# Earlier start for the last set: strided transposes into PSUM, last job's mid-norm on the vector engine, early gathers, and a retuned tail order

A Trainium2 kernel in raw Bass, reviewed for correctness before it was run.

## The reference

~~~python
import numpy as np
import jax
import jax.numpy as jnp
def _softmax(x, axis=-1):
    return jax.nn.softmax(x, axis=axis)
def _gelu(x):
    return jax.nn.gelu(x, approximate=True)
def _silu(x):
    return jax.nn.silu(x)
def _sigmoid(x):
    return jax.nn.sigmoid(x)
def _layernorm(x, axis=-1, eps=1e-05):
    m = jnp.mean(x, axis=axis, keepdims=True)
    v = jnp.var(x, axis=axis, keepdims=True)
    return (x - m) / jnp.sqrt(v + eps)
def _scatter_add(tgt, idx, src, axis=0):
    return tgt.at[idx].add(src)
def _segment_sum(src, seg, n):
    return jax.ops.segment_sum(src, seg, n)
kernel_name = 'mk_macaron_d1_jaxref_r8_e9f776'
def setup_inputs(seed: int=0):
    np.random.seed(seed)
    _w = jnp.asarray
    def _L0_attn_setup():
        import jax, jax.numpy as jnp
        import numpy as np
        DILATION_RATE = 4
        SEGMENT_SIZE = 64
        key = jax.random.key(seed)
        x = jax.random.normal(key, (4, 1024, 128), dtype=jnp.float32)
        return {'x': x}
    _L0_attn_in = _L0_attn_setup()
    def _L0_ffn_setup():
        import jax, jax.numpy as jnp
        import numpy as np
        B, S, D, H, E, K, F = (1, 128, 128, 16, 8, 2, 512)
        def layernorm(x, g, b, eps=1e-05):
            m = x.mean(-1, keepdims=True)
            v = ((x - m) ** 2).mean(-1, keepdims=True)
            return (x - m) * jax.lax.rsqrt(v + eps) * g + b
        key = jax.random.key(seed)
        ks = jax.random.split(key, 8)
        n = lambda k, shape, sc: jax.random.normal(k, shape, dtype=jnp.float32) * sc
        return {'x': n(ks[0], (B, S, D), 1.0), 'w_qkv': n(ks[1], (D, 3 * D), D ** (-0.5)), 'w_o': n(ks[2], (D, D), D ** (-0.5)), 'g1': jnp.ones((D,), jnp.float32), 'b1': jnp.zeros((D,), jnp.float32), 'wg': n(ks[3], (D, E), D ** (-0.5)), 'w1': n(ks[4], (E, D, F), D ** (-0.5)), 'bb1': jnp.zeros((E, F), jnp.float32), 'w2': n(ks[5], (E, F, D), F ** (-0.5)), 'bb2': jnp.zeros((E, D), jnp.float32), 'g2': jnp.ones((D,), jnp.float32), 'b2': jnp.zeros((D,), jnp.float32)}
    _L0_ffn_in = _L0_ffn_setup()
    _d = {'L0_attn_x': _L0_attn_in['x'], 'L0_ffn_w_qkv': _L0_ffn_in['w_qkv'], 'L0_ffn_w_o': _L0_ffn_in['w_o'], 'L0_ffn_g1': _L0_ffn_in['g1'], 'L0_ffn_b1': _L0_ffn_in['b1'], 'L0_ffn_wg': _L0_ffn_in['wg'], 'L0_ffn_w1': _L0_ffn_in['w1'], 'L0_ffn_bb1': _L0_ffn_in['bb1'], 'L0_ffn_w2': _L0_ffn_in['w2'], 'L0_ffn_bb2': _L0_ffn_in['bb2'], 'L0_ffn_g2': _L0_ffn_in['g2'], 'L0_ffn_b2': _L0_ffn_in['b2']}
    _x0 = _d['L0_attn_x']
    _d['L0_attn_x'] = jax.random.normal(jax.random.fold_in(jax.random.key(seed), 1), (16, 256, 128), dtype=_x0.dtype)
    del _x0
    return _d
def reference(L0_attn_x, L0_ffn_w_qkv, L0_ffn_w_o, L0_ffn_g1, L0_ffn_b1, L0_ffn_wg, L0_ffn_w1, L0_ffn_bb1, L0_ffn_w2, L0_ffn_bb2, L0_ffn_g2, L0_ffn_b2):
    def _L0_attn_ref(x):
        import jax, jax.numpy as jnp
        import numpy as np
        DILATION_RATE = 4
        SEGMENT_SIZE = 64
        r, seg = (DILATION_RATE, SEGMENT_SIZE)
        B, S, D = x.shape
        n = S // r
        g = n // seg
        scale = 1.0 / jnp.sqrt(jnp.asarray(D, dtype=x.dtype))
        xs = x.reshape(B, g, seg, r, D)
        scores = jnp.einsum('bgqrd,bgkrd->brgqk', xs, xs) * scale
        probs = jax.nn.softmax(scores, axis=-1)
        out = jnp.einsum('brgqk,bgkrd->bgqrd', probs, xs)
        return out.reshape(B, S, D) / r
    def _L0_ffn_ref(x, w_qkv, w_o, g1, b1, wg, w1, bb1, w2, bb2, g2, b2):
        import jax, jax.numpy as jnp
        import numpy as np
        B, S, D, H, E, K, F = (1, 128, 128, 16, 8, 2, 512)
        def layernorm(x, g, b, eps=1e-05):
            m = x.mean(-1, keepdims=True)
            v = ((x - m) ** 2).mean(-1, keepdims=True)
            return (x - m) * jax.lax.rsqrt(v + eps) * g + b
        b, s, d = x.shape
        hd = d // H
        qkv = x @ w_qkv
        q, k, v = jnp.split(qkv, 3, axis=-1)
        to_heads = lambda t: t.reshape(b, s, H, hd).transpose(0, 2, 1, 3)
        q, k, v = (to_heads(q), to_heads(k), to_heads(v))
        scores = jnp.einsum('bhqd,bhkd->bhqk', q, k) / jnp.sqrt(jnp.float32(hd))
        causal = jnp.tril(jnp.ones((s, s), bool))
        scores = jnp.where(causal, scores, jnp.finfo(scores.dtype).min)
        attn = jax.nn.softmax(scores, axis=-1)
        o = jnp.einsum('bhqk,bhkd->bhqd', attn, v)
        o = o.transpose(0, 2, 1, 3).reshape(b, s, d) @ w_o
        h = layernorm(x + o, g1, b1)
        probs = jax.nn.softmax(h @ wg, axis=-1)
        topv, topi = jax.lax.top_k(probs, K)
        topv = topv / topv.sum(-1, keepdims=True)
        w = (topv[..., None] * jax.nn.one_hot(topi, E, dtype=h.dtype)).sum(-2)
        h1 = jax.nn.gelu(jnp.einsum('bsd,edf->ebsf', h, w1) + bb1[:, None, None, :])
        y = jnp.einsum('ebsf,efd->ebsd', h1, w2) + bb2[:, None, None, :]
        moe = jnp.einsum('ebsd,bse->bsd', y, w)
        return layernorm(h + moe, g2, b2)
    x = L0_attn_x
    x = x + 0.5 * _L0_ffn_ref(_layernorm(x, axis=-1), L0_ffn_w_qkv, L0_ffn_w_o, L0_ffn_g1, L0_ffn_b1, L0_ffn_wg, L0_ffn_w1, L0_ffn_bb1, L0_ffn_w2, L0_ffn_bb2, L0_ffn_g2, L0_ffn_b2)
    x = x + _L0_attn_ref(_layernorm(x, axis=-1))
    x = x + 0.5 * _L0_ffn_ref(_layernorm(x, axis=-1), L0_ffn_w_qkv, L0_ffn_w_o, L0_ffn_g1, L0_ffn_b1, L0_ffn_wg, L0_ffn_w1, L0_ffn_bb1, L0_ffn_w2, L0_ffn_bb2, L0_ffn_g2, L0_ffn_b2)
    return x
_drawn_inputs = setup_inputs
def setup_inputs(seed=0):
    import zlib
    import numpy as np
    out = dict(_drawn_inputs(seed))
    spreads = {'L0_ffn_g1': (1.0, 0.2),
     'L0_ffn_b1': (0.0, 0.1),
     'L0_ffn_bb1': (0.0, 0.303),
     'L0_ffn_bb2': (0.0, 0.1),
     'L0_ffn_g2': (1.0, 0.2),
     'L0_ffn_b2': (0.0, 0.1)}
    factors = {}
    for name, (base, spread) in spreads.items():
        noise = np.random.default_rng([zlib.crc32(name.encode()), seed]).standard_normal(out[name].shape)
        drawn = base * np.exp(spread * noise) if base else spread * noise
        out[name] = jnp.asarray(drawn.astype(out[name].dtype))
    for name, factor in factors.items():
        out[name] = (out[name] * factor).astype(out[name].dtype)
    return out
~~~

## The kernel before

This version passed the check below.

Parts that the change does not touch are left out, as marked.

~~~python
from contextlib import ExitStack
import concourse.bass as bass
from concourse import mybir
ALU = mybir.AluOpType
ACT = mybir.ActivationFunctionType
AX = mybir.AxisListType
F32 = mybir.dt.float32
BF16 = mybir.dt.bfloat16
U32 = mybir.dt.uint32
I32 = mybir.dt.int32
P = 128
SEQS, S, D = 16, 256, 128
HEADS, HD = 16, 8
E, F = 8, 512
RATE = 4
PHASE = S // RATE
CHUNKS = SEQS // 2
TOK = 2 * S
TT = TOK // P
FC = F // P
GROUPS = 4
EPS = 1e-5
MASKED = -1e30
SLOT = 32
BLOCKS = S // SLOT
JOBS = 2 * CHUNKS
SET_SIZES = (2, 2, 2, 2, 2, 2, 2, 2)
STRETCHES = (0, 1, 2, 2, 2, 2, 3, 4)
SETS = len(SET_SIZES)
FIRST_JOB = tuple(sum(SET_SIZES[:s]) for s in range(SETS + 1))
SET_OF = tuple(s for s in range(SETS) for _ in range(SET_SIZES[s]))
SET_TT = max(SET_SIZES) * TT
BATCH = 3
def set_tiles(s):
    return (2 * SET_SIZES[s] * TT * P + E * (P - 1)) // P
def set_batches(s):
    return -(-set_tiles(s) // BATCH)
FIRST_TILE = tuple(sum(set_tiles(i) for i in range(s)) for s in range(SETS + 1))
FIRST_BATCH = tuple(sum(set_batches(i) for i in range(s)) for s in range(SETS + 1))
TILES = max(set_tiles(s) for s in range(SETS))
TILE_SET = tuple(s for s in range(SETS) for _ in range(set_tiles(s)))
BATCH_SET = tuple(s for s in range(SETS) for _ in range(set_batches(s)))
RING = 4
PROBS = 3
WEIGHTS = 6
KEPT = 6
DEPTH = 3
ACTS = 4
ROW = 2 * F + FC + D
LAST_TILE = FIRST_TILE[SETS - 1]
SPARE = min(10, set_tiles(SETS - 1) - WEIGHTS)
def batch_tiles(s, q):
    return range(BATCH * q, min(BATCH * q + BATCH, set_tiles(s)))
def first_slot(s):
    return SET_TT - SET_SIZES[s] * TT
PLACES = {
    "scores0": ((-1.107, -1.915, -1.983, -2.079), (-1.987, -1.85, -1.792, -1.737), (-1.992, -1.952, -2.054,
        -1.967), (-2.032, -2.012, -1.935, -1.86), (-1.844, -2.131, -2.037, -1.851)),
    "scores1": ((-0.979, -1.287, -1.78, -1.708), (-1.416, -1.562, -1.742, -1.601), (-1.395, -1.326, -1.654,
        -1.583), (-1.51, -1.198, -1.633, -1.427), (-1.381, -1.329, -1.584, -1.411)),
# ... lines 61 to 92 left out
    "spread1": ((2.211, -0.766), (1.697, -1.045), (-3.235, -3.93), (-3.239, -1.343), (-3.252, -3.323)),
    "project0": ((-1.406, -3.01), (-3.192, -3.084), (-3.22, -3.024), (-2.842, -3.023), (-3.184, -3.047)),
    "spread0": ((2.838, 0.202), (-1.53, -2.211), (-2.23, -2.025), (-2.103, -2.63), (-1.993, -2.724)),
    "values": ((-1.069, -1.976), (-1.665, -1.783), (-2.101, -1.862), (-1.826, -1.675), (-2.112, -1.868)),
    "bias": ((-0.871,), (), (), (), ()),
    "residual": ((0.959, 0.417), (1.974, -0.684), (1.148, -1.194), (1.223, 0.952), (2.81, -0.244)),
    "merge": ((4.935, 4.982), (4.809, 4.899), (5.178, 4.997), (5.139, 5.042), (5.164, 5)),
    "attn_out": ((5.365, 5.241), (5.992, 5.312), (5.484, 5.294), (5.497, 5.324), (5.409, 5.342)),
    "mid_norm": ((5.401, 5.464), (6.447, 5.768), (5.604, 5.551), (6.115, 5.589), (5.687, 5.38)),
    "mid_norm_apply": ((6.143, 6.214), (6.975, 6.245), (6.121, 6.214), (6.249, 5.873), (6.041, 5.974)),
    "turn_mid": ((6.619, 6.996), (7.144, 6.74), (7.106, 6.744), (6.875, 6.62), (6.783, 6.863)),
    "route": ((7.18, 7.183), (7.43, 7.028), (7.335, 7.189), (7.251, 7.099), (6.929, 7.34)),
    "gate": ((7.78, 7.322), (9.036, 7.189), (7.338, 7.305), (7.738, 7.574), (7.592, 7.534)),
    "rank": ((11.699,), (11.73,), (11.649,), (11.734,), (12.005,)),
    "early": ((), (), (), (), (8.05,)),
    "load_tiles": ((13.226, 12.517, 11.659, 12.033, 11.784, 11.842, 12.226, 12.623),
        (12.932, 12.135, 11.551, 11.901, 12.489, 12.563, 11.719, 11.971),
        (13.18, 12.199, 13.514, 12.669, 11.867, 12.637, 11.709, 12.818),
        (13.316, 12.353, 11.785, 11.319, 11.251, 12.29, 12.163, 12.657),
        (13.005, 12.243, 12.144, 11.843, 11.763, 12.576, 13.351, 12.851)),
    "turn_tiles": ((14.808, 14.634, 14.682, 14.381, 14.276, 14.454, 13.75, 14.294),
        (14.683, 13.796, 14.781, 14.448, 13.867, 13.708, 13.668, 14.512),
        (14.761, 13.811, 14.76, 14.319, 14.305, 14.443, 14.592, 14.49),
        (14.788, 14.31, 14.729, 13.921, 13.683, 13.97, 13.584, 14.029),
        (14.59, 13.63, 13.945, 13.523, 14.027, 14.137, 14.544, 13.67)),
    "store_tiles": ((14.38, 14.038, 14.52, 15.997, 15.103, 15.079, 15.182, 14.29),
        (15.269, 15.594, 16.224, 15.347, 14.423, 15.221, 15.391, 14.673),
        (15.579, 15.013, 15.351, 14.84, 15.159, 14.683, 14.667, 14.627),
        (14.585, 14.297, 15.792, 15.899, 15.068, 15.678, 14.788, 14.352),
        (15.268, 15.135, 16.085, 16.761, 16.592, 16.667, 16.623, 16.875)),
    "gather0": ((22.527, 22.576), (22.423, 22.463), (22.461, 22.56), (21.699, 22.893), (21.241, 22.905)),
    "gather1": ((22.659, 22.83), (22.886, 23.255), (22.726, 23.098), (22.33, 22.905), (22.414, 23.039)),
    "gather2": ((22.963, 23.366), (23.188, 23.826), (22.939, 23.16), (22.623, 23.482), (22.521, 23.93)),
    "gather3": ((23.064, 23.674), (23.322, 23.831), (23.047, 23.763), (23.33, 24.727), (22.899, 26.09)),
    "combine": ((24.406, 24.116), (24.071, 24.149), (24.51, 24.102), (25.95, 27.7), (23.936, 23.52)),
    "end_norm": ((24.539, 24.452), (24.318, 24.614), (24.532, 24.868), (26.108, 27.75), (24.4, 26.205)),
    "end_norm_apply": ((24.692, 25.03), (24.834, 24.887), (24.861, 25.083), (28.65, 27.9), (24.401, 23.402)),
    "end_add": ((24.966, 25.798), (24.991, 25.316), (24.987, 25.537), (29.05, 28.521), (24.406, 24.351)),
    "store": ((), (), (26.312, 26.019), (33.935, 34.683), (29.55, 31.262)),
    "long_norm": ((25.015, 24.82), (25.033, 24.695), (25.034, 24.603), (), ()),
    "long_norm_apply": ((25.242, 24.967), (25.323, 25.058), (25.257, 25.056), (), ()),
    "long_turn": ((25.455, 25.456), (25.655, 25.361), (25.449, 25.481), (), ()),
    "long_scores0": ((25.743, 25.674), (25.68, 25.629), (25.647, 25.651), (), ()),
    "long_scores1": ((26.122, 27.633), (25.812, 26.5), (25.797, 26.278), (), ()),
    "long_values0": ((25.926, 26.393), (26.91, 26.263), (26.126, 26.123), (), ()),
    "long_values1": ((26.263, 28.446), (26.967, 28.577), (26.264, 28.386), (), ()),
    "scatter": ((12.159, 12.25, 12.394, 12.445, 12.758, 12.945, 13.288, 13.718),
# ... lines 140 to 177 left out
ENGINES = {
# ... lines 179 to 188 left out
BY_SEQUENCE = ("scores", "exps", "weigh", "expand", "shift", "rows")
BY_SET = ("early", "rank", "scatter", "load_tiles", "turn_tiles", "store_tiles", "first", "second", "load_weights")
# ... lines 191 to 266 left out
ORDER = make_orders()
IN_RING = ("turn", "project", "bias", "values", "weigh", "rows", "merge", "attn_out", "turn_mid", "route", "early", "rank",
           "turn_tiles", "first", "second", "long_turn", "long_scores", "long_values")
RING_NO = {p: n for n, p in enumerate(p for p in ORDER["PE"] if p[0] in IN_RING)}
QUAD_NO = {p: n for n, p in enumerate(p for p in ORDER["PE"] if p[0] in ("scores", "exps"))}
EXP_NO = {p: n for n, p in enumerate(p for p in ORDER["PE"] if p[0] == "exps")}
EXP_KINDS, GELU_KINDS = ("exps", "gate", "long_scores"), ("first",)
# ... lines 274 to 277 left out
NEW_TABLE = table_changes()
def build(nc, x, w_qkv, w_o, g1, b1, wg, w1, bb1, w2, bb2, g2, b2, out):
    x_phases = x.rearrange("(c q) (n h g) d -> c g n q h d", q=2, h=2, g=2)
    out_phases = out.rearrange("(c q) (n h g) d -> c g n q h d", q=2, h=2, g=2)
    parts = nc.dram_tensor("query_key_parts", [2, 2, P, TOK], F32, kind="Internal").ap()
    packed = nc.dram_tensor("expert_weights", [E * P, ROW], F32, kind="Internal").ap()
    packed_of = packed.rearrange("(e p) n -> e p n", e=E)
    sorted_h = [nc.dram_tensor(f"sorted_rows{i}", [TILES * P, D], F32, kind="Internal").ap() for i in range(DEPTH)]
    sorted_y = [nc.dram_tensor(f"sorted_outputs{i}", [TILES * P, D], F32, kind="Internal").ap() for i in range(DEPTH)]
    with ExitStack() as ctx:
        def sb(name, shape, dt=F32):
            return ctx.enter_context(nc.sbuf_tensor(name, shape, dt))
        def sem(name):
            return ctx.enter_context(nc.semaphore(name))
# ... lines 292 to 351 left out
        ps_quad = ctx.enter_context(nc.psum_tensor("ps_quad", [P, 4, 512], F32))
        ps_ring = ctx.enter_context(nc.psum_tensor("ps_ring", [P, RING, 512], F32))
# ... lines 354 to 382 left out
        def full(eng, piece):
            eng.wait_ge(ring_full, RING_NO[piece] + 1)
        def free_sem(piece):
            return ring_free[RING_NO[piece] % RING]
        def freed(eng, piece):
            eng.wait_ge(free_sem(piece), RING_NO[piece] // RING + 1)
        def pair_used(eng, piece, a):
            eng.wait_ge(pair_full[a], QUAD_NO[piece] + 1)
        def pair_emptied(eng, piece, a):
            eng.wait_ge(pair_free[a], QUAD_NO[piece] + 1)
        NORM, MID, END, LONG = range(4)
# ... lines 394 to 416 left out
            return FIRST_TILE[s] + t
        def batch_no(s, q):
            return FIRST_BATCH[s] + q
        def tile_of(k):
            return TILE_SET[k], k - FIRST_TILE[TILE_SET[k]]
        def batch_of(n):
            return BATCH_SET[n], n - FIRST_BATCH[BATCH_SET[n]]
        def batches_stored(s, par):
            return 16 * ((FIRST_BATCH[s + 1] + 1 - par) // 2)
        def rows_scattered(s):
            return sum(2 * 16 * TT * SET_SIZES[i] for i in range(s % DEPTH, s + 1, DEPTH))
        SMALL = 7
        PACKED = 3 + E
        CONSTANTS_POOL = 4
        CONSTANTS_DVE = 4
        block = ctx.enter_context(nc.Block())
        @block.sync
        def _(sp):
            def load_chunk(c):
# ... lines 436 to 482 left out
            def load_tiles(s, q):
                if q == 0:
                    sp.wait_ge(scattered[s % DEPTH], rows_scattered(s))
                n = batch_no(s, q)
                if n >= 2:
# ... lines 488 to 492 left out
            def load_weights(s, t):
                k = tile_no(s, t)
                if t == 0:
                    sp.wait_ge(places_ready, s + 1 if s < SETS - 1 else SETS + 1)
                if k == LAST_TILE:
                    full(sp, ("rows", 2 * JOBS - 1, 1))
# ... lines 499 to 506 left out
            def store_tiles(s, q):
# ... lines 508 to 510 left out
                sp.dma_start(sorted_y[s % DEPTH][BATCH * q * P:(BATCH * q + k) * P, :].rearrange("(t p) d -> p t d", p=P),
                             tile_y[:, n % 2, 0:k, :]).then_inc(tile_y_out[n % 2], 16)
            def store_sequence(c, q):
                for g in range(2):
# ... lines 515 to 532 left out
                if (kind, *at) == ("spread", 1, 0):
                    pack()
            sp.wait_ge(stored, 64 * CHUNKS)
        @block.tensor
        def _(pe):
            def turn(m):
                pe.wait_ge(xn_ready, m + 1)
                take(pe, ("turn", m))
                for tt in range(TT):
                    mm = pe.transpose(bank(("turn", m))[:, tt * P:(tt + 1) * P], xn[:, m % 4, tt, :], ident[:, :])
                mm.then_inc(ring_full, 1)
            def project(m, which):
                use = ("project", m, which)
                if m == 0:
                    pe.wait_ge(w_in, 16)
                freed(pe, ("turn", m))
                take(pe, use)
                pe.matmul(bank(use), wqkv[:, which * D:(which + 1) * D], xn_t[:, :], start=True, stop=True
                          ).then_inc(ring_full, 1)
# ... lines 552 to 593 left out
            def exps(n, j):
                at, par = n % 2 * S, n // 2 % 2
                if j == 0:
                    pe.wait_ge(shift_ready, n + 1)
                    pe.wait_ge(parts_in[1][par], 64 * (n // 4 + 1))
                for a in range(2):
                    pe.wait_ge(pair_free[a], QUAD_NO["exps", n, j])
# ... lines 601 to 633 left out
                                      ident[:, :])
                mm.then_inc(ring_full, 1)
            def merge(m):
                use = ("merge", m)
                for n in (2 * m, 2 * m + 1):
                    for qt in range(2):
                        freed(pe, ("rows", n, qt))
                take(pe, use)
                for tt in range(TT):
                    mm = pe.transpose(bank(use)[:, tt * P:(tt + 1) * P], attn[:, tt, :], ident[:, :])
                mm.then_inc(ring_full, 1)
            def attn_out(m):
                use = ("attn_out", m)
                if m == 0:
                    pe.wait_ge(small_in, 16 * SMALL)
                freed(pe, ("merge", m))
                take(pe, use)
                for tt in range(TT):
                    mm = pe.matmul(bank(use)[:, tt * P:(tt + 1) * P], attn_feat[:, tt * P:(tt + 1) * P], wo[:, :],
                                   start=True, stop=True)
                mm.then_inc(ring_full, 1)
            def turn_mid(m):
                use = ("turn_mid", m)
                pe.wait_ge(h_ready, m + 1)
                take(pe, use)
                for tt in range(TT):
                    mm = pe.transpose(bank(use)[:, tt * P:(tt + 1) * P], h_rows[:, m % KEPT, tt, :], ident[:, :])
                mm.then_inc(ring_full, 1)
            def route(m):
                use = ("route", m)
                freed(pe, ("turn_mid", m))
# ... lines 665 to 668 left out
                mm.then_inc(ring_full, 1)
            def rank(s):
                use = ("rank", s)
                pe.wait_ge(chosen_ready, FIRST_JOB[s + 1])
                take(pe, use)
                pe.matmul(bank(use)[:, first_slot(s) * E:(SET_TT + 1) * E], before_bf[:, :],
# ... lines 675 to 680 left out
                mm.then_inc(ring_full, 1)
            def early(s):
                use = ("early", s)
                pe.wait_ge(chosen_ready, FIRST_JOB[s] + 1)
                take(pe, use)
                pe.matmul(bank(use)[:, 0:TT * E], before_bf[:, :],
# ... lines 687 to 751 left out
            for kind, *at in ORDER["PE"]:
                if kind in pieces:
                    pieces[kind](*at)
        @block.scalar
        def _(sc):
            def turn(m):
                if m:
                    full(sc, ("values", m - 1))
                full(sc, ("turn", m))
                sc.activation(xn_t[:, :].rearrange("p (q n r) -> p q r n", q=2, r=RATE),
                              bank(("turn", m)).rearrange("p (q r n) -> p q r n", q=2, r=RATE), ACT.Copy
                              ).then_inc(free_sem(("turn", m)), 1)
            def project(m, which):
                if which:
                    if m >= 2:
                        sc.wait_ge(parts_out[which], 16 * (m - 1))
                        pair_used(sc, ("scores", 2 * m - 3, GROUPS - 1), 1)
                    full(sc, ("project", m, which))
                    sc.activation(qk[:, m % 2, which, :], bank(("project", m, which)), ACT.Copy
                                  ).then_inc(free_sem(("project", m, which)), 1)
            def exps(n, j):
                r = EXP_NO["exps", n, j]
# ... lines 774 to 780 left out
            def weigh(n, j):
                use = ("weigh", n, j)
                if n >= 2 and j == 0:
                    full(sc, ("rows", n - 2, 1))
                full(sc, use)
                sc.activation(attn_t[:, n % 2, j, :], bank(use)[:, 0:S], ACT.Copy).then_inc(free_sem(use), 1)
            def merge(m):
                if m:
                    full(sc, ("route", m - 1))
                full(sc, ("merge", m))
                sc.activation(attn_feat[:, :].rearrange("p (q r n) -> p q n r", q=2, r=RATE),
                              bank(("merge", m)).rearrange("p (q n r) -> p q n r", q=2, r=RATE), ACT.Copy
                              ).then_inc(free_sem(("merge", m)), 1)
            def gate(m):
                sc.wait_ge(gap_ready, m + 1)
                sc.activation(gap_exp[:, :], gap[:, :], ACT.Exp).then_inc(gap_exp_ready, 1)
            def turn_tiles(s, q):
                use, n = ("turn_tiles", s, q), batch_no(s, q)
                if n >= 2:
                    s2, q2 = batch_of(n - 2)
                    full(sc, ("first", s2, batch_tiles(s2, q2)[-1]))
                full(sc, use)
                k = len(batch_tiles(s, q))
                sc.activation(tile_t[:, n % 2, 0:k, :].rearrange("p t k -> p (t k)"), bank(use)[:, 0:k * P], ACT.Copy
                              ).then_inc(free_sem(use), 1)
            def first(s, t):
                use, k = ("first", s, t), tile_no(s, t)
# ... lines 808 to 810 left out
                for f in range(FC):
                    ins = sc.activation(act[:, k % ACTS, f, :], bank(use)[:, f * P:(f + 1) * P], ACT.Gelu_apprx_tanh,
                                        bias=weights_of(k)[:, 2 * F + f:2 * F + f + 1])
                ins.then_inc(free_sem(use), 1)
            def long_turn(c):
                if c:
                    full(sc, ("long_scores", c - 1, 1))
                full(sc, ("long_turn", c))
                sc.activation(long_xn_t[:, :], bank(("long_turn", c)), ACT.Copy).then_inc(free_sem(("long_turn", c)), 1)
            def long_scores(c, b):
                use = ("long_scores", c, b)
# ... lines 822 to 825 left out
                for r in range(2):
                    at = slice(PHASE * r, PHASE * r + PHASE)
                    ins = sc.activation(long_e[at, b, :, at], pairs[at, :, at], ACT.Exp, scale=D ** -0.5)
                ins.then_inc(free_sem(use), 1)
            def bias():
                sc.wait_ge(small_in, 16 * SMALL)
                sc.activation(g2_half[:, :], g2_row[:, :], ACT.Copy, scale=0.5)
                sc.activation(b2_half[:, :], b2_row[:, :], ACT.Copy, scale=0.5).then_inc(halved, 1)
                full(sc, ("bias",))
                sc.activation(bb1_t[:, :], bank(("bias",))[:, 0:E * FC], ACT.Copy).then_inc(free_sem(("bias",)), 1)
                freed(sc, ("bias",))
                sc.sem_inc(bias_ready, 1)
# ... lines 838 to 854 left out
        def _(dve):
# ... lines 856 to 890 left out
            def project(m, which):
                if not which:
# ... lines 893 to 895 left out
                    dve.tensor_copy(qk[:, m % 2, which, :], bank(("project", m, which))
                                    ).then_inc(free_sem(("project", m, which)), 1)
            def project_values(m):
                use = ("values", m)
# ... lines 900 to 904 left out
                dve.tensor_copy(values[:, m % 2, :, :, 0:HD],
                                bank(use).rearrange("p (t h d) -> p t h d", t=TT, h=HEADS)).then_inc(free_sem(use), 1)
            def expand(n):
                m, at = n // 2, n % 2 * S
# ... lines 909 to 927 left out
            def shift(n):
# ... lines 929 to 931 left out
                step(dve.transpose(shift_rows[:, :], shift_cols[:, :, :].rearrange("p b r -> p (b r)")))
                dve.wait_ge(parts_in[0][par], 64 * (n // 4 + 1))
                if n >= 2:
                    pair_used(dve, ("exps", n - 2, GROUPS - 1), 1)
# ... lines 936 to 939 left out
            def rows(n, qt):
# ... lines 941 to 947 left out
                dve.tensor_tensor(attn[:, tt, :].rearrange("p (h d) -> p h d", h=HEADS), heads[:, :, 0:HD],
                                  denom[:, qt, :].unsqueeze(2).broadcast_to([P, HEADS, HD]), ALU.mult
                                  ).then_inc(free_sem(use), 1)
            def attn_out(m):
                use = ("attn_out", m)
                full(dve, use)
                dve.tensor_tensor(xn[:, m % 4, :, :], bank(use).rearrange("p (t d) -> p t d", t=TT),
                                  xn[:, m % 4, :, :], ALU.add).then_inc(free_sem(use), 1)
            def mid_norm(m):
                freed(dve, ("attn_out", m))
                statistics(MID, lambda tt: xn[:, m % 4, tt, :])
            def mid_norm_apply(m):
                normalise(MID, m, lambda tt: xn[:, m % 4, tt, :], lambda tt: xn[:, m % 4, tt, :]).then_inc(mid_ready, 1)
            def turn_mid(m):
                use = ("turn_mid", m)
                full(dve, ("attn_out", m))
                full(dve, use)
                dve.tensor_copy(h_t[:, :], bank(use)).then_inc(free_sem(use), 1)
            def route(m):
                use = ("route", m)
                full(dve, use)
                dve.tensor_copy(logits[:, :, :], bank(use)[:, 0:TT * E].rearrange("p (t e) -> p t e", t=TT)
                                ).then_inc(free_sem(use), 1)
                freed(dve, use)
                for tt in range(TT):
# ... lines 973 to 975 left out
                if m:
                    dve.wait_ge(gap_exp_ready, m)
                dve.tensor_tensor(gap[:, :], top8[:, :, 1], top8[:, :, 0], ALU.subtract).then_inc(gap_ready, 1)
                for tt in range(TT):
                    ins = dve.max_index(top8_at[:, tt, :], top8[:, tt, :], logits[:, tt, :])
                step(ins)
                settle()
                step(dve.tensor_copy(top_at[:, :, :], top8_at[:, :, 0:2].rearrange("p t n -> p n t")))
            def gate(m):
                s = SET_OF[m]
                first = first_slot(s) + (m - FIRST_JOB[s]) * TT
# ... lines 987 to 1003 left out
            def tiles_and_bases(s, rows_of):
# ... lines 1005 to 1011 left out
                settle()
            def early(s):
                use, slots = ("early", s), slice(0, TT)
                full(dve, use)
# ... lines 1016 to 1021 left out
                dve.tensor_tensor(places[:, slots, :], counts[:, slots, :],
                                  early_base[:, :].unsqueeze(1).broadcast_to([P, TT, E]), ALU.add
                                  ).then_inc(free_sem(use), 1)
                step(dve.tensor_scalar(early_rows[:, :], early_rows[:, :], float(P), None, ALU.mult))
                freed(dve, use)
# ... lines 1027 to 1083 left out
            def rank(s):
# ... lines 1085 to 1099 left out
                dve.tensor_tensor(places[:, slots, :], counts[:, slots, :],
                                  base_e[:, :].unsqueeze(1).broadcast_to([P, SET_TT - first_slot(s), E]), ALU.add
                                  ).then_inc(free_sem(use), 1)
                step(dve.tensor_tensor(passed[:, :, :], base_e[0:1, 1:E].unsqueeze(1).broadcast_to([1, TILES, E - 1]),
                                       tile_start[0:1, :].unsqueeze(2).broadcast_to([1, TILES, E - 1]), ALU.is_le))
# ... lines 1105 to 1113 left out
                if s >= DEPTH:
                    dve.wait_ge(combined, FIRST_JOB[s - DEPTH + 1])
                dve.tensor_scalar(expert_at[:, s % DEPTH, :], expert_f[:, :], float(P), None, ALU.mult)
                dve.tensor_copy(place[:, s % DEPTH, :].rearrange("p (n t) -> p n t", n=2)[:, :, slots], place_f[:, :, slots]
                                ).then_inc(places_ready, 1)
            def second(s, t):
                use, k, n = ("second", s, t), tile_no(s, t), batch_no(s, t // BATCH)
                if n >= 2 and t % BATCH == 0:
                    dve.wait_ge(tile_y_out[n % 2], 16 * (n // 2))
                full(dve, use)
                dve.tensor_tensor(tile_y[:, n % 2, t % BATCH, :], bank(use)[:, 0:D],
                                  weights_of(k)[:, 2 * F + FC:ROW], ALU.add).then_inc(free_sem(use), 1)
                if t == batch_tiles(s, t // BATCH)[-1]:
                    freed(dve, use)
                    dve.sem_inc(tile_y_ready, 1)
            def combine_last():
# ... lines 1130 to 1140 left out
                    settle()
                    step(dve.bn_stats(stats[:, END, tt, :], first[:, tt, :]))
                    settle()
                    step(dve.bn_aggr(moments[:, END, tt, :], stats[:, END, tt, :]))
                    settle()
                    if tt < TT - 1:
                        dve.scalar_tensor_tensor(out=first[:, tt, :], in0=first[:, tt, :],
                                                 scalar=moments[:, END, tt, 0:1], in1=g2_half[:, :],
                                                 op0=ALU.subtract, op1=ALU.mult)
                dve.tensor_scalar(var_eps[:, END, :], moments[:, END, :, 1], EPS, None, ALU.add
                                  ).then_inc(var_ready[END], 1)
                step(dve.scalar_tensor_tensor(out=first[:, TT - 1, :], in0=first[:, TT - 1, :],
                                              scalar=moments[:, END, TT - 1, 0:1], in1=g2_half[:, :],
                                              op0=ALU.subtract, op1=ALU.mult))
            def scale_centred(m):
                rows = picked[:, m % 2, 0, :, :]
                for tt in range(TT):
                    ins = dve.scalar_tensor_tensor(out=rows[:, tt, :], in0=rows[:, tt, :], scalar=moments[:, END, tt, 0:1],
                                                   in1=g2_half[:, :], op0=ALU.subtract, op1=ALU.mult)
                step(ins)
            def add_scaled(m):
                rows = picked[:, m % 2, 0, :, :]
                dve.wait_ge(residual_ready, m + 1)
                settle()
                dve.wait_ge(rstd_ready[END], m + 1)
                for tt in range(TT):
                    out_rows = chunk_rows(m)[:, tt, :]
                    ins = dve.scalar_tensor_tensor(out=out_rows, in0=rows[:, tt, :], scalar=rstd[:, END, tt:tt + 1],
                                                   in1=out_rows, op0=ALU.mult, op1=ALU.add)
                ins.then_inc(result_ready, 1)
            def finish_last():
                m = JOBS - 1
                rows = picked[:, m % 2, 0, :, :]
                dve.wait_ge(residual_ready, m + 1)
                settle()
                dve.wait_ge(rstd_ready[END], m + 1)
                for tt in range(TT):
                    out_rows = chunk_rows(m)[:, tt, :]
                    ins = dve.scalar_tensor_tensor(out=out_rows, in0=rows[:, tt, :], scalar=rstd[:, END, tt:tt + 1],
                                                   in1=out_rows, op0=ALU.mult, op1=ALU.add)
                    if tt % 2:
                        ins.then_inc(last_result, 1)
            def combine(m):
                if m == JOBS - 1:
                    return combine_last()
                rows = picked[:, m % 2, 0, :, :]
                dve.wait_ge(gathered[m % 2], 128 * (m // 2 + 1))
                for tt in range(TT):
# ... lines 1189 to 1193 left out
                for tt in range(TT):
                    ins = dve.scalar_tensor_tensor(out=rows[:, tt, :], in0=picked[:, m % 2, 1, tt, :],
                                                   scalar=gates[:, m % 8, 1, tt:tt + 1], in1=rows[:, tt, :],
                                                   op0=ALU.mult, op1=ALU.add)
                ins.then_inc(combined, 1)
            def end_norm(m):
                if m == JOBS - 1:
                    return
                rows = picked[:, m % 2, 0, :, :]
                dve.wait_ge(combined, m + 1)
                statistics(END, lambda tt: rows[:, tt, :])
            def end_norm_apply(m):
                if m == JOBS - 1:
                    return
                if m == JOBS - 2:
                    return scale_centred(m)
                rows = picked[:, m % 2, 0, :, :]
                normalise(END, m, lambda tt: rows[:, tt, :], lambda tt: rows[:, tt, :]).then_inc(end_normed, 1)
            def end_add(m):
                if m == JOBS - 1:
                    return finish_last()
# ... lines 1215 to 1227 left out
            def long_values(c, b):
# ... lines 1229 to 1234 left out
                for qt in range(2):
                    tt = 2 * b + qt
                    ins = dve.scalar_tensor_tensor(out=rows[:, tt, :], in0=pair[:, qt, 0:D],
                                                   scalar=long_rec[:, tt:tt + 1], in1=rows[:, tt, :],
                                                   op0=ALU.mult, op1=ALU.add)
                ins.then_inc(free_sem(use), 1)
            dve.memset(q4[:, :, :], 0.0)
            dve.memset(shift_cols[:, :, :], 0.0).then_inc(const_dve, 1)
# ... lines 1243 to 1275 left out
        def _(pool):
            def exps(n, j):
                r = EXP_NO["exps", n, j]
                for a in range(2):
                    pair_emptied(pool, ("exps", n, j), a)
                    both = probs[:, r % PROBS, 2 * a:2 * a + 2, 0:2 * P].rearrange("p i (b q) -> p i b q", b=2)
                    pool.affine_select(out=both, in_=both, compare_op=ALU.is_ge, fill=0.0, base=0,
                                       pattern=[[0, 2], [0, 2], [1, P]], channel_multiplier=-1).then_inc(selected, 1)
            def powers(which, n):
                pool.wait_ge(var_ready[which], n + 1)
                pool.tensor_tensor(rstd[:, which, :], var_eps[:, which, :], power[:, :], ALU.pow
                                   ).then_inc(rstd_ready[which], 1)
            def norm(m):
                powers(NORM, m)
            def mid_norm(m):
                powers(MID, m)
            def end_norm(m):
                powers(END, m)
            def long_norm(c):
                powers(LONG, c)
            def residual(m):
                if m == 0:
                    pool.wait_ge(halved, 1)
                pool.wait_ge(xn_ready, m + 1)
                pool.tensor_tensor(chunk_rows(m), chunk_rows(m), b2_half[:, :].unsqueeze(1).broadcast_to([P, TT, D]),
                                   ALU.add).then_inc(residual_ready, 1)
            def mid_norm_apply(m):
                if m >= KEPT:
                    pool.wait_ge(combined, m - KEPT + 1)
                if m == 0:
                    pool.wait_ge(small_in, 16 * SMALL)
                pool.wait_ge(mid_ready, m + 1)
                pool.tensor_tensor(xn[:, m % 4, :, :], xn[:, m % 4, :, :],
                                   g1_row[:, :].unsqueeze(1).broadcast_to([P, TT, D]), ALU.mult).then_inc(h_scaled, 1)
                pool.wait_ge(h_scaled, m + 1)
                pool.tensor_tensor(h_rows[:, m % KEPT, :, :], xn[:, m % 4, :, :],
                                   b1_row[:, :].unsqueeze(1).broadcast_to([P, TT, D]), ALU.add).then_inc(h_ready, 1)
            def scatter(s, t):
                if t == 0:
                    pool.wait_ge(places_ready, s + 1)
                if s == SETS - 1 and t == TT:
                    pool.wait_ge(places_ready, SETS + 1)
                if s == 0 and t == 0:
                    pool.wait_ge(zeroed, 16 * DEPTH)
                if s >= DEPTH and t == 0:
                    for par in range(2):
                        pool.wait_ge(tile_y_out[par], batches_stored(s - DEPTH, par))
                m, slot = FIRST_JOB[s] + t // TT, first_slot(s) + t
                for n in range(2):
                    pool.indirect_dma_start(
                        sorted_h[s % DEPTH][:, :],
                        bass.IndirectOffsetOnAxis(place[:, s % DEPTH, n * SET_TT + slot:n * SET_TT + slot + 1], 0),
                        h_rows[:, m % KEPT, t % TT, :], None).then_inc(scattered[s % DEPTH], 16)
            def gather(m, tt):
                s = SET_OF[m]
                slot = first_slot(s) + (m - FIRST_JOB[s]) * TT + tt
                if tt == 0:
                    for par in range(2):
                        pool.wait_ge(tile_y_out[par], batches_stored(s, par))
                    if m >= 2:
                        pool.wait_ge(result_ready, m - 1)
                if s == SETS - 2:
                    order = (m - FIRST_JOB[s]) * TT + tt
                    pool.wait_ge(tile_y_ready, batch_no(SETS - 1, order // 2) + 1)
                landed = last_rows_in[tt] if m == JOBS - 1 else gathered[m % 2]
                for n in range(2):
                    pool.indirect_dma_start(
                        picked[:, m % 2, n, tt, :], None, sorted_y[s % DEPTH][0:set_tiles(s) * P, :],
                        bass.IndirectOffsetOnAxis(place[:, s % DEPTH, n * SET_TT + slot:n * SET_TT + slot + 1], 0)
                        ).then_inc(landed, 16)
            def end_norm_apply(m):
                if m >= JOBS - 2:
                    return
                pool.wait_ge(end_normed, m + 1)
                pool.tensor_tensor(picked[:, m % 2, 0, :, :], picked[:, m % 2, 0, :, :],
                                   g2_half[:, :].unsqueeze(1).broadcast_to([P, TT, D]), ALU.mult
                                   ).then_inc(end_scaled, 1)
# ... lines 1353 to 1388 left out
_INS = ['L0_attn_x', 'L0_ffn_w_qkv', 'L0_ffn_w_o', 'L0_ffn_g1', 'L0_ffn_b1', 'L0_ffn_wg', 'L0_ffn_w1',
        'L0_ffn_bb1', 'L0_ffn_w2', 'L0_ffn_bb2', 'L0_ffn_g2', 'L0_ffn_b2']
def kernel(**inputs):
# ... lines 1392 to 1397 left out
    for name in _INS:
        a = _np.ascontiguousarray(inputs[name])
        arrays[f"in_{name}"] = a
        args.append(nc.dram_tensor(f"in_{name}", a.shape, _mybir.dt.from_np(a.dtype), kind="ExternalInput").ap())
    out = nc.dram_tensor("out_rows", [SEQS, S, D], _mybir.dt.float32, kind="ExternalOutput").ap()
# ... lines 1403 to 1406 left out
~~~

## The change

The change shortens the kernel's tail. PE transposes now write `turn` and `merge` results to PSUM already in their final token order, so ScalarE only makes plain copies. For the last job, VectorE finishes the middle layernorm itself instead of handing the rows to Pool. The gathers of the last set's first job start once the first `EARLY_TILES` tiles are stored. The last variance goes through the `MID` slot, and the order table is adjusted to match.

~~~diff
--- before.py
+++ after.py
@@ -47,8 +47,10 @@
 DEPTH = 3
 ACTS = 4
 ROW = 2 * F + FC + D
 LAST_TILE = FIRST_TILE[SETS - 1]
+EARLY_TILES = (2 * TT * P + E * (P - 1)) // P
+EARLY_BATCHES = -(-EARLY_TILES // BATCH)
 SPARE = min(10, set_tiles(SETS - 1) - WEIGHTS)
 def batch_tiles(s, q):
     return range(BATCH * q, min(BATCH * q + BATCH, set_tiles(s)))
 def first_slot(s):
@@ -98,13 +100,13 @@
     "residual": ((0.959, 0.417), (1.974, -0.684), (1.148, -1.194), (1.223, 0.952), (2.81, -0.244)),
     "merge": ((4.935, 4.982), (4.809, 4.899), (5.178, 4.997), (5.139, 5.042), (5.164, 5)),
     "attn_out": ((5.365, 5.241), (5.992, 5.312), (5.484, 5.294), (5.497, 5.324), (5.409, 5.342)),
     "mid_norm": ((5.401, 5.464), (6.447, 5.768), (5.604, 5.551), (6.115, 5.589), (5.687, 5.38)),
-    "mid_norm_apply": ((6.143, 6.214), (6.975, 6.245), (6.121, 6.214), (6.249, 5.873), (6.041, 5.974)),
-    "turn_mid": ((6.619, 6.996), (7.144, 6.74), (7.106, 6.744), (6.875, 6.62), (6.783, 6.863)),
-    "route": ((7.18, 7.183), (7.43, 7.028), (7.335, 7.189), (7.251, 7.099), (6.929, 7.34)),
-    "gate": ((7.78, 7.322), (9.036, 7.189), (7.338, 7.305), (7.738, 7.574), (7.592, 7.534)),
-    "rank": ((11.699,), (11.73,), (11.649,), (11.734,), (12.005,)),
+    "mid_norm_apply": ((6.143, 6.214), (6.975, 6.245), (6.121, 6.214), (6.249, 5.873), (6.041, 5.85)),
+    "turn_mid": ((6.619, 6.996), (7.144, 6.74), (7.106, 6.744), (6.875, 6.62), (6.783, 6.37)),
+    "route": ((7.18, 7.183), (7.43, 7.028), (7.335, 7.189), (7.251, 7.099), (6.929, 6.9)),
+    "gate": ((7.78, 7.322), (9.036, 7.189), (7.338, 7.305), (7.738, 7.574), (7.592, 7.1)),
+    "rank": ((11.699,), (11.73,), (11.649,), (11.734,), (11.45,)),
     "early": ((), (), (), (), (8.05,)),
     "load_tiles": ((13.226, 12.517, 11.659, 12.033, 11.784, 11.842, 12.226, 12.623),
         (12.932, 12.135, 11.551, 11.901, 12.489, 12.563, 11.719, 11.971),
         (13.18, 12.199, 13.514, 12.669, 11.867, 12.637, 11.709, 12.818),
@@ -118,17 +120,17 @@
     "store_tiles": ((14.38, 14.038, 14.52, 15.997, 15.103, 15.079, 15.182, 14.29),
         (15.269, 15.594, 16.224, 15.347, 14.423, 15.221, 15.391, 14.673),
         (15.579, 15.013, 15.351, 14.84, 15.159, 14.683, 14.667, 14.627),
         (14.585, 14.297, 15.792, 15.899, 15.068, 15.678, 14.788, 14.352),
-        (15.268, 15.135, 16.085, 16.761, 16.592, 16.667, 16.623, 16.875)),
-    "gather0": ((22.527, 22.576), (22.423, 22.463), (22.461, 22.56), (21.699, 22.893), (21.241, 22.905)),
-    "gather1": ((22.659, 22.83), (22.886, 23.255), (22.726, 23.098), (22.33, 22.905), (22.414, 23.039)),
-    "gather2": ((22.963, 23.366), (23.188, 23.826), (22.939, 23.16), (22.623, 23.482), (22.521, 23.93)),
-    "gather3": ((23.064, 23.674), (23.322, 23.831), (23.047, 23.763), (23.33, 24.727), (22.899, 26.09)),
+        (15.268, 15.135, 16.085, 16.761, 16.2, 16.667, 16.623, 16.875)),
+    "gather0": ((22.527, 22.576), (22.423, 22.463), (22.461, 22.56), (21.699, 22.893), (20.66, 22.905)),
+    "gather1": ((22.659, 22.83), (22.886, 23.255), (22.726, 23.098), (22.33, 22.905), (20.67, 23.039)),
+    "gather2": ((22.963, 23.366), (23.188, 23.826), (22.939, 23.16), (22.623, 25.2), (20.76, 23.1)),
+    "gather3": ((23.064, 23.674), (23.322, 23.831), (23.047, 23.763), (23.33, 25.3), (20.77, 23.2)),
     "combine": ((24.406, 24.116), (24.071, 24.149), (24.51, 24.102), (25.95, 27.7), (23.936, 23.52)),
-    "end_norm": ((24.539, 24.452), (24.318, 24.614), (24.532, 24.868), (26.108, 27.75), (24.4, 26.205)),
-    "end_norm_apply": ((24.692, 25.03), (24.834, 24.887), (24.861, 25.083), (28.65, 27.9), (24.401, 23.402)),
-    "end_add": ((24.966, 25.798), (24.991, 25.316), (24.987, 25.537), (29.05, 28.521), (24.406, 24.351)),
+    "end_norm": ((24.539, 24.452), (24.318, 24.614), (24.532, 24.868), (26.11, 27.75), (24.4, 26.205)),
+    "end_norm_apply": ((24.692, 25.03), (24.834, 24.887), (24.861, 25.083), (26.97, 27.9), (24.401, 23.402)),
+    "end_add": ((24.966, 25.798), (24.991, 25.316), (24.987, 25.537), (28.45, 30.8), (25.3, 24.351)),
     "store": ((), (), (26.312, 26.019), (33.935, 34.683), (29.55, 31.262)),
     "long_norm": ((25.015, 24.82), (25.033, 24.695), (25.034, 24.603), (), ()),
     "long_norm_apply": ((25.242, 24.967), (25.323, 25.058), (25.257, 25.056), (), ()),
     "long_turn": ((25.455, 25.456), (25.655, 25.361), (25.449, 25.481), (), ()),
@@ -422,8 +424,10 @@
         def batch_of(n):
             return BATCH_SET[n], n - FIRST_BATCH[BATCH_SET[n]]
         def batches_stored(s, par):
             return 16 * ((FIRST_BATCH[s + 1] + 1 - par) // 2)
+        def early_batches_stored(par):
+            return 16 * ((FIRST_BATCH[SETS - 1] + EARLY_BATCHES + 1 - par) // 2)
         def rows_scattered(s):
             return sum(2 * 16 * TT * SET_SIZES[i] for i in range(s % DEPTH, s + 1, DEPTH))
         SMALL = 7
         PACKED = 3 + E
@@ -538,9 +542,11 @@
             def turn(m):
                 pe.wait_ge(xn_ready, m + 1)
                 take(pe, ("turn", m))
                 for tt in range(TT):
-                    mm = pe.transpose(bank(("turn", m))[:, tt * P:(tt + 1) * P], xn[:, m % 4, tt, :], ident[:, :])
+                    of_seq = bank(("turn", m))[:, tt // 2 * S:tt // 2 * S + S]
+                    mm = pe.transpose(of_seq.rearrange("p (n h g) -> p h g n", h=2, g=2)[:, tt % 2, :, :],
+                                      xn[:, m % 4, tt, :], ident[:, :])
                 mm.then_inc(ring_full, 1)
             def project(m, which):
                 use = ("project", m, which)
                 if m == 0:
@@ -639,9 +645,11 @@
                     for qt in range(2):
                         freed(pe, ("rows", n, qt))
                 take(pe, use)
                 for tt in range(TT):
-                    mm = pe.transpose(bank(use)[:, tt * P:(tt + 1) * P], attn[:, tt, :], ident[:, :])
+                    of_seq = bank(use)[:, tt // 2 * S:tt // 2 * S + S].rearrange("p (r n) -> p n r", r=RATE)
+                    mm = pe.transpose(of_seq[:, P // RATE * (tt % 2):P // RATE * (tt % 2) + P // RATE, :], attn[:, tt, :],
+                                      ident[:, :])
                 mm.then_inc(ring_full, 1)
             def attn_out(m):
                 use = ("attn_out", m)
                 if m == 0:
@@ -757,11 +765,9 @@
             def turn(m):
                 if m:
                     full(sc, ("values", m - 1))
                 full(sc, ("turn", m))
-                sc.activation(xn_t[:, :].rearrange("p (q n r) -> p q r n", q=2, r=RATE),
-                              bank(("turn", m)).rearrange("p (q r n) -> p q r n", q=2, r=RATE), ACT.Copy
-                              ).then_inc(free_sem(("turn", m)), 1)
+                sc.activation(xn_t[:, :], bank(("turn", m)), ACT.Copy).then_inc(free_sem(("turn", m)), 1)
             def project(m, which):
                 if which:
                     if m >= 2:
                         sc.wait_ge(parts_out[which], 16 * (m - 1))
@@ -787,11 +793,9 @@
             def merge(m):
                 if m:
                     full(sc, ("route", m - 1))
                 full(sc, ("merge", m))
-                sc.activation(attn_feat[:, :].rearrange("p (q r n) -> p q n r", q=2, r=RATE),
-                              bank(("merge", m)).rearrange("p (q n r) -> p q n r", q=2, r=RATE), ACT.Copy
-                              ).then_inc(free_sem(("merge", m)), 1)
+                sc.activation(attn_feat[:, :], bank(("merge", m)), ACT.Copy).then_inc(free_sem(("merge", m)), 1)
             def gate(m):
                 sc.wait_ge(gap_ready, m + 1)
                 sc.activation(gap_exp[:, :], gap[:, :], ACT.Exp).then_inc(gap_exp_ready, 1)
             def turn_tiles(s, q):
@@ -955,9 +959,27 @@
                                   xn[:, m % 4, :, :], ALU.add).then_inc(free_sem(use), 1)
             def mid_norm(m):
                 freed(dve, ("attn_out", m))
                 statistics(MID, lambda tt: xn[:, m % 4, tt, :])
+            def last_mid_norm_apply():
+                m = JOBS - 1
+                rows = xn[:, m % 4, :, :]
+                for tt in range(TT):
+                    ins = dve.scalar_tensor_tensor(out=rows[:, tt, :], in0=rows[:, tt, :], scalar=moments[:, MID, tt, 0:1],
+                                                   in1=g1_row[:, :], op0=ALU.subtract, op1=ALU.mult)
+                step(ins)
+                dve.wait_ge(h_ready, m)
+                dve.wait_ge(combined, m - KEPT + 1)
+                dve.wait_ge(rstd_ready[MID], m + 1)
+                settle()
+                for tt in range(TT):
+                    ins = dve.scalar_tensor_tensor(out=h_rows[:, m % KEPT, tt, :], in0=rows[:, tt, :],
+                                                   scalar=rstd[:, MID, tt:tt + 1], in1=b1_row[:, :],
+                                                   op0=ALU.mult, op1=ALU.add)
+                ins.then_inc(h_ready, 1)
             def mid_norm_apply(m):
+                if m == JOBS - 1:
+                    return last_mid_norm_apply()
                 normalise(MID, m, lambda tt: xn[:, m % 4, tt, :], lambda tt: xn[:, m % 4, tt, :]).then_inc(mid_ready, 1)
             def turn_mid(m):
                 use = ("turn_mid", m)
                 full(dve, ("attn_out", m))
@@ -1146,10 +1168,10 @@
                     if tt < TT - 1:
                         dve.scalar_tensor_tensor(out=first[:, tt, :], in0=first[:, tt, :],
                                                  scalar=moments[:, END, tt, 0:1], in1=g2_half[:, :],
                                                  op0=ALU.subtract, op1=ALU.mult)
-                dve.tensor_scalar(var_eps[:, END, :], moments[:, END, :, 1], EPS, None, ALU.add
-                                  ).then_inc(var_ready[END], 1)
+                dve.tensor_scalar(var_eps[:, MID, :], moments[:, END, :, 1], EPS, None, ALU.add
+                                  ).then_inc(var_ready[MID], 1)
                 step(dve.scalar_tensor_tensor(out=first[:, TT - 1, :], in0=first[:, TT - 1, :],
                                               scalar=moments[:, END, TT - 1, 0:1], in1=g2_half[:, :],
                                               op0=ALU.subtract, op1=ALU.mult))
             def scale_centred(m):
@@ -1172,12 +1194,12 @@
                 m = JOBS - 1
                 rows = picked[:, m % 2, 0, :, :]
                 dve.wait_ge(residual_ready, m + 1)
                 settle()
-                dve.wait_ge(rstd_ready[END], m + 1)
+                dve.wait_ge(rstd_ready[MID], JOBS + 1)
                 for tt in range(TT):
                     out_rows = chunk_rows(m)[:, tt, :]
-                    ins = dve.scalar_tensor_tensor(out=out_rows, in0=rows[:, tt, :], scalar=rstd[:, END, tt:tt + 1],
+                    ins = dve.scalar_tensor_tensor(out=out_rows, in0=rows[:, tt, :], scalar=rstd[:, MID, tt:tt + 1],
                                                    in1=out_rows, op0=ALU.mult, op1=ALU.add)
                     if tt % 2:
                         ins.then_inc(last_result, 1)
             def combine(m):
@@ -1289,8 +1311,10 @@
                 powers(NORM, m)
             def mid_norm(m):
                 powers(MID, m)
             def end_norm(m):
+                if m == JOBS - 1:
+                    return powers(MID, JOBS)
                 powers(END, m)
             def long_norm(c):
                 powers(LONG, c)
             def residual(m):
@@ -1299,8 +1323,10 @@
                 pool.wait_ge(xn_ready, m + 1)
                 pool.tensor_tensor(chunk_rows(m), chunk_rows(m), b2_half[:, :].unsqueeze(1).broadcast_to([P, TT, D]),
                                    ALU.add).then_inc(residual_ready, 1)
             def mid_norm_apply(m):
+                if m == JOBS - 1:
+                    return
                 if m >= KEPT:
                     pool.wait_ge(combined, m - KEPT + 1)
                 if m == 0:
                     pool.wait_ge(small_in, 16 * SMALL)
@@ -1328,20 +1354,22 @@
                         h_rows[:, m % KEPT, t % TT, :], None).then_inc(scattered[s % DEPTH], 16)
             def gather(m, tt):
                 s = SET_OF[m]
                 slot = first_slot(s) + (m - FIRST_JOB[s]) * TT + tt
+                early = m == FIRST_JOB[SETS - 1]
                 if tt == 0:
                     for par in range(2):
-                        pool.wait_ge(tile_y_out[par], batches_stored(s, par))
+                        pool.wait_ge(tile_y_out[par], early_batches_stored(par) if early else batches_stored(s, par))
                     if m >= 2:
                         pool.wait_ge(result_ready, m - 1)
                 if s == SETS - 2:
                     order = (m - FIRST_JOB[s]) * TT + tt
                     pool.wait_ge(tile_y_ready, batch_no(SETS - 1, order // 2) + 1)
                 landed = last_rows_in[tt] if m == JOBS - 1 else gathered[m % 2]
                 for n in range(2):
                     pool.indirect_dma_start(
-                        picked[:, m % 2, n, tt, :], None, sorted_y[s % DEPTH][0:set_tiles(s) * P, :],
+                        picked[:, m % 2, n, tt, :], None,
+                        sorted_y[s % DEPTH][0:(EARLY_TILES if early else set_tiles(s)) * P, :],
                         bass.IndirectOffsetOnAxis(place[:, s % DEPTH, n * SET_TT + slot:n * SET_TT + slot + 1], 0)
                         ).then_inc(landed, 16)
             def end_norm_apply(m):
                 if m >= JOBS - 2:
~~~

## The check

The check is the build for the chip, then a run in the instruction-level simulator with its race detector on. The run must end, and the outputs must be finite and agree with the reference within bounds. The ways it can end:

A. it passes
B. a data race: two accesses to the same memory (SBUF, PSUM or DRAM) that nothing orders, a PSUM bank conflict among them
C. a semaphore race: a wait that different increments can meet, or an increment or clear that is not ordered with a wait and can change what the wait sees
D. deadlock or hang: instructions wait on each other for ever, whether the build finds the cycle, the simulator stops, or the run times out
E. NaN or inf turns up in an output or on the way
F. wrong values: finite, but they differ from the reference by more than the check allows
G. a read of memory that was never written or still holds another tile's data, or an access out of bounds
H. the build refuses the kernel: no space, an operand or instruction that the hardware rules do not allow, or a check of the builder such as low-precision accumulation
I. the chip stops the program with an error

## The review, before the run

**Transposed layouts.** Tile `tt = 2q + h` holds row `p = 64g + n`, which is token `4n + 2h + g`.
- The old ScalarE copy put it at column `256q + 4n + r`, with `r = 2h + g`. The new output `"p (n h g) -> p h g n"` indexed `[:, tt % 2, :, :]` walks g, then n with step 4, from base `256q + 2h`. The columns are the same.
- For `merge`, row p is `n = 32*(tt % 2) + p // 4`, `r = p % 4`. The new AP walks 32 n, then 4 r with step 64, so it lands at `256q + 64r + n` as before.
- Each output has 128 fp32 elements and stays inside one bank. Four transposes shared a bank before, and nothing accumulates. The Trainium skill's PSUM page restricts strided transposes for 1- and 2-byte elements, not fp32.
- A three-dimensional `out` on `pe.transpose` is a small build risk.

**Last mid-norm on VectorE.**
- `moments[:, MID]` is read straight after `statistics`, the pattern that `scale_centred` already uses. `step(ins)` and `settle()` cover the in-place read-back.
- `g1_row` and `b1_row` come by DMA. VectorE has no new `small_in` wait, but Pool and PE both waited `16 * SMALL` at job 0. Their later increments (`rstd_ready`, `ring_full`) reach VectorE first.
- `h_rows` slot 15 % 6 = 3 last belonged to job 9. `combined >= 10` follows job 9's scatter, gather and combine.
- `h_ready` now has two incrementers. `dve.wait_ge(h_ready, m)` with m = 15 puts VectorE's sixteenth increment behind Pool's fifteen, so `turn_mid(14)` cannot be released by it.
- Pool skips job 15, so `mid_ready` and `h_scaled` stop at 15 on both sides.
- The scatter of job 15 follows VectorE's write through `h_ready`, `turn_mid`, `route`, `rank` and `places_ready`.

**Variance through `MID`.** `var_ready[MID]` gets 16 increments plus one, and `powers(MID, JOBS)` waits for 17. It raises `rstd_ready[MID]` to 17, and `finish_last` waits for `JOBS + 1` = 17. VectorE had waited for 16 before overwriting `var_eps[:, MID]`. END needs only 15, for jobs 0–14.

**Early gathers.**
- `EARLY_TILES` = (1024 + 1016) // 128 = 15 and `EARLY_BATCHES` = 5. `FIRST_BATCH[7]` = 56, so batches 0–60 must be stored: 31 even (496) and 30 odd (480). The formula gives exactly these.
- `second` waits for the preceding store of its parity, so a later store cannot fill these counts.
- The gather reads rows 0–1919. Batch 5 starts at row 1920, so the stores still in flight are disjoint.
- Eight experts padded to tiles need at most 15 tiles for 1024 rows. The indices fit if `early` packs from tile 0, which its hidden lines must do.
- `picked[0]` is protected by `result_ready >= 13`, that is `end_add(12)`.

**Order and deadlock.** For the pieces up to `gate`, the table fits a spacing of four per job.
- On Pool, `end_norm(12)` is at 74.11, `end_norm_apply(12)` at 74.97 and `gather(14, *)` at 76.66–76.77. `gather(13, 2..3)` are at 74.2–74.3, before them.
- On VectorE, `end_add(12)` is at 76.45, after its Pool inputs. `store_tiles(7, 4)` on SP is at 76.2.
- `end_norm_apply(13)` at 76.9 now also needs `second(7, 14)`, since Pool's `end_norm(13)` at 76.75 stands behind `gather(14, 0)`. The store of its batch, `store_tiles(7, 4)`, is at 76.2, so `second(7, 14)` is very probably earlier.
- For job 15, apply 65.85, turn 66.37, route 66.9, gate 67.1 and rank 67.45 keep their dependency order.

**Least trusted.** `gather(15)` waits for `result_ready >= 14`, which is a count. It must mean that `end_add(13)` has released `picked[1]`. If these pieces too are spaced by four per job, `end_add(14)` is at 81.3 and `end_add(13)` at 82.8, which looks inverted. The old keys, 80.406 and 80.521, had the same relation and passed, and no visible DVE piece falls between them in either version, all on the same assumed spacing. The hidden `make_orders` or `end_add` must already settle it, and the change does not alter that relation.

**Numerics.** Only the order of two fp32 multiplications changes, for one job.

Chances: A 0.67, B 0.11, C 0.03, D 0.07, E 0.01, F 0.04, G 0.02, H 0.04, I 0.01.

Forecast: A

## The result

The version passed the check. It also gave the right result on a Trainium2 chip.

## Which parts matter

Each of these was run through the same check:

- the change without its part at lines 643 to 763 (from `mm = pe.transpose(bank(use)[:, tt * P:(tt + 1) * P], attn[:, tt, :], i`) of the kernel before: gave wrong values ("output 0 (16, 256, 128): relative error 1.851e-01 (under 2e-2 is asked for); farthest at (10, 16, 79): 5.883013725280762 for 0.6496591567993164")
- the change without its part at lines 791 to 1151 (from `sc.activation(attn_feat[:, :].rearrange("p (q r n) -> p q n r", q=2, r`) of the kernel before: deadlocked ("DeadlockException: Deadlock detected! / simulate(): machine quiescent with 10 timeline(s) still parked — deadlock: /   core 0 I-11515: parked on SemWait { wait: SyncWait { sync_type: semaphore, id: 130, ant_name: Some("h_ready"), wait_mode: sem_ge_imm, wait_value: Some(16), wait_reg: None }, receive_overhead_ns: 12 }")
- the change without its part at lines 1176 to 1293 (from `dve.wait_ge(rstd_ready[END], m + 1)`) of the kernel before: deadlocked ("DeadlockException: Deadlock detected! / simulate(): machine quiescent with 10 timeline(s) still parked — deadlock: /   core 0 I-18852: parked on SemWait { wait: SyncWait { sync_type: semaphore, id: 182, ant_name: Some("rstd_ready2"), wait_mode: sem_ge_imm, wait_value: Some(16), wait_reg: None }, receive_overhead_ns: 7 }")

## Why

The version passes because each job that moved to another engine, semaphore slot or copy moved at both ends. Three runs with a part left out show this for the transposes, the last mid-norm and the last variance.

**Transposed layouts.** PE now writes `turn` through `of_seq.rearrange("p (n h g) -> p h g n", h=2, g=2)[:, tt % 2, :, :]` and ScalarE makes a plain copy. Row `64g + n` of tile `2q + h` lands at column `256q + 4n + 2h + g`, where the old ScalarE copy put it. `merge` lands at `256q + 64r + n`, also as before.

The first left-out part held the new PE side of `merge` and the new ScalarE side of `turn`. Without it, `turn` was reordered twice and `merge` not at all, and the run gave "relative error 1.851e-01". The run does not separate the two halves.

**Last mid-norm.** Pool's `mid_norm_apply` returns for `m == JOBS - 1`, so Pool raises `h_ready` only 15 times. `last_mid_norm_apply` on VectorE supplies the sixteenth with `ins.then_inc(h_ready, 1)`.

In the second left-out run VectorE fell back to `normalise(...).then_inc(mid_ready, 1)`, which no Pool piece then consumed. The parked wait was `h_ready` with `wait_value: Some(16)`. The only printed wait that reaches 16 is `pe.wait_ge(h_ready, m + 1)` of `turn_mid` at m = 15. That part also held the ScalarE `merge` copy and the `var_ready[MID]` line, which this run does not judge.

`dve.wait_ge(h_ready, m)` puts VectorE's increment behind all fifteen of Pool's. If jobs are spaced by four, VectorE's own `turn_mid` at m = 14 (62.78) stands before this piece (65.85) and already waits for PE's `turn_mid` at m = 14, so the wait may be a second guard; no run left it out alone. `dve.wait_ge(combined, m - KEPT + 1)` waits for 10 before slot 15 % 6 = 3 of `h_rows`, last used by job 9, is rewritten.

**Last variance.** `combine_last` raises `var_ready[MID]` to 17, Pool's `powers(MID, JOBS)` waits for 17 and raises `rstd_ready[MID]` to 17, and `finish_last` waits for `JOBS + 1`.

In the third left-out run `combine_last` still raised `MID`. Pool's `end_norm` at m = 15 then waited for `var_ready[END] >= 16`, which stops at 15. Later, `finish_last` waited for `rstd_ready[END] >= 16`, which only that Pool piece could raise. The message names `rstd_ready2` and 16; END is 2. It does not name Pool's wait.

**Early gathers.** `EARLY_TILES` is 2040 // 128 = 15 and `EARLY_BATCHES` is 5. `FIRST_BATCH[SETS - 1]` is 56, so batches 0 to 60 must be stored: 31 even ones (496) and 30 odd ones (480), as `early_batches_stored` returns.

`second` waits for `16 * (n // 2)` before it fills `tile_y` for batch n. Batch 62 therefore cannot add to the even count below 496, nor batch 61 to the odd count below 480. The gather reads rows 0 to 1919 and batch 5 starts at row 1920, so later stores are disjoint. One batch fewer would have let the gather overlap the store of batch 4 (not run).

**Not settled.** No run isolates the gathers, the table or PE's side of `turn`. If the closing pieces too are spaced by four per job, `end_add` for job 14 is keyed at 81.3 and for job 13 at 82.8, while the gather of job 15 only counts `result_ready >= 14`. The clean race detector shows that the accesses were ordered; what orders them is not printed.

## On a chip

The version also gave the right result on a Trainium2 chip, so nothing known stays open for that run, though one run does not cover every timing of the DMAs and engines. The Trainium skill's PSUM page limits strided transposes for 1- and 2-byte elements, which these fp32 ones are not, but says that a non-contiguous PSUM access pattern slows matmuls. What the strided outputs cost in time is not shown.

## The review in hindsight

The forecast was right. The deciding steps were concrete: column formulas for both transposes, 15 + 1 increments on `h_ready`, 17 on `var_ready[MID]` and `rstd_ready[MID]`, and 496 and 480 for the early gathers. The left-out runs bear out the first three; the last has no run of its own. The build closed its doubt about a three-dimensional transpose output.

The weak step is the least trusted place. The review took `end_add` for job 14 to be keyed before job 13, from a spacing of four per job that no printed line gives for these pieces, so that a count of 14 on `result_ready` might not mean that `picked[1]` is free. It closed this with "The old keys, 80.406 and 80.521, had the same relation and passed". That is an inference from an earlier pass. It holds by the result, but no printed line closes it.

The claim that `second(7, 14)` is "very probably earlier" was likewise left as a likelihood. Both depend on code that is left out, and the review gave them room in its chances.

## What to carry to other kernels

When a reordering moves from the copy into the transpose, write the destination column as a formula for both versions and check that exactly one side reorders; a mismatch gave finite wrong values here. When one trip of a loop moves to another engine or semaphore slot, count increments against waits at every end of the chain: the two hand-overs that were left half-moved above deadlocked, each with a parked wait for 16 in its message. When two engines raise one semaphore, look for a wait that puts one behind the other.
